# A change to a kernel

A Trainium2 kernel in raw Bass. Each change is traced through the code before it is run; then its result is given, and at the end why.

## The inputs

The reference program's inputs, by name, type and shape:

~~~text
x: float32 [1250, 1024]
src: int32 [40000]
dst: int32 [40000]
L0_gnn_W1: float32 [1024, 1500]
L0_gnn_b1: float32 [1500]
L0_gnn_W2: float32 [1500, 1024]
L0_gnn_b2: float32 [1024]
L0_ffn_W: float32 [1024, 1024]
L0_ffn_Wp: float32 [256, 1024]
L0_ffn_bp: float32 [256]
L0_ffn_sim: float32 [256, 4]
L0_ffn_temp: float32 [1]
L0_ffn_Wd0: float32 [1, 1024]
L0_ffn_Wu0: float32 [1024, 1]
L0_ffn_Wd1: float32 [2, 1024]
L0_ffn_Wu1: float32 [1024, 2]
L0_ffn_Wd2: float32 [4, 1024]
L0_ffn_Wu2: float32 [1024, 4]
L0_ffn_Wd3: float32 [8, 1024]
L0_ffn_Wu3: float32 [1024, 8]
~~~

## The kernel

This version passes the check below. Parts that the changes do not touch are left out, as marked.

~~~python
from contextlib import ExitStack
from math import sqrt
import numpy as np
import concourse.bass as bass
from concourse import mybir
ALU = mybir.AluOpType
ACT = mybir.ActivationFunctionType
F32 = mybir.dt.float32
F16 = mybir.dt.float16
I32 = mybir.dt.int32
AX_X = mybir.AxisListType.X
P = 128
N = 1250
D = 1024
MID = 1500
E = 40000
PROJ = 256
RANKS = (1, 2, 4, 8)
NEXP = len(RANKS)
R = sum(RANKS)
PD = PROJ + R
CLAMP_MAX = float(np.log(1.0 / 0.01))
NT = -(-N // P)
FT = D // P
MT = -(-MID // P)
W = 32
NWIN = NT * P // W
WPT = P // W
KEYS = NT * W
NCH = -(-E // P)
CG = -(-NCH // P)
CROWS = CG * P
DSPLIT = [(0, 417), (417, 417), (834, 416)]
MIDP = MT * P
HALF = MIDP // 2
GP = 96
X_SCALE = 1024.0
T1_SCALE = 8.0
KG = 4
KRING = 16
SRING = 32
SLOTS = MT + 1
def rows(t, n):
    return min(P, n - t * P)
def window_slots():
    out = []
    for w in range(NWIN):
        u0, u1 = (min(1.0, sqrt(v * W / N)) for v in (w, w + 1))
        p = u1 - u0
        out.append(int(E * p + 5 * sqrt(E * p * (1 - p)) + P - 2) // P + 1)
    return out
WSLOTS = window_slots()
WFIRST = [sum(WSLOTS[:w]) for w in range(NWIN + 1)]
NSLOT = WFIRST[NWIN]
assert NSLOT <= 512
NG = -(-NSLOT // KG)
NBLK = -(-NSLOT // P)
REST_WINS = [w for w in range(NWIN) if P * WSLOTS[w] + 1 > 2048]
REST_TILES = 1 + max(REST_WINS) // WPT
assert REST_WINS == list(range(WPT * REST_TILES))
FSLOT = 24
NF = -(-NSLOT // FSLOT)
AHEAD = 5
def feature_pieces(i):
    out, c, end = [], i * FSLOT, min((i + 1) * FSLOT, NSLOT)
    while c < end:
        n = min(end - c, P - c % P)
        out.append((c // P, c % P, n, (c - i * FSLOT) * P))
        c += n
    return out
DEG_AT, ROOT_AT, SCALE_AT, SOURCE_AT, LO_AT = ({NWIN: []} for _ in range(5))
for g in range(NT):
    w0 = WPT * g + WPT + 1
    for table, w in ((DEG_AT, w0), (ROOT_AT, w0 + 1), (SCALE_AT, max(w0 + 3, 18 + g // 3)),
                     (SOURCE_AT, max(w0 + 3, 19 + 2 * g)), (LO_AT, max(w0 + 5, 22 + 2 * g))):
        table.setdefault(min(w, NWIN), []).append(g)
SQ_A = 8
SQ_AT = {29 + i: (i,) for i in range(SQ_A)}
W1_AT = {f: range(3 * (f - 2), min(3 * (f - 1), 2 * FT)) for f in range(2, FT)}
W2_AT = {7: (0, 1, 2), 8: (3, 4, 5), 9: (6, 7, 8), 10: (9, 10), 11: (11,)}
def build(nc, x, src_rows, dst_rows, ranges, line, member, W1, b1, W2, b2, WT, WpdT, bp, simT, temp, WuT, out):
    with ExitStack() as ctx:
        def sb(name, shape, dt):
            return ctx.enter_context(nc.sbuf_tensor(name, shape, dt))
        def sem(name):
            return ctx.enter_context(nc.semaphore(name))
        adj = sb("adj", [P, NT, NT * P], F16)
        arena2 = sb("arena2", [P, 2 * NT * D + NT * NT * P], F16)
        arena3 = sb("arena3", [P, SLOTS * 2048], F16)
        arena4 = sb("arena4", [P, 2 * NT * D], F16)
        class Carve:
            def __init__(self, arena, size):
                self.arena, self.at, self.size = arena, 0, size
            def take(self, n, dt=F16):
                words = n * (2 if dt != F16 else 1)
                v = self.arena[:, self.at:self.at + words]
                self.at += words
                assert self.at <= self.size, (self.at, self.size)
                return v if dt == F16 else v.bitcast(dt)
        A2, A3, A4 = 2 * NT * D + NT * NT * P, SLOTS * 2048, 2 * NT * D
        c = Carve(arena2, A2)
        xs_hi = c.take(NT * D).rearrange("p (t f) -> p t f", t=NT)
        xs_lo = c.take(NT * D).rearrange("p (t f) -> p t f", t=NT)
        adj_rest = c.take(NT * NT * P).rearrange("p (t d) -> p t d", t=NT)
# ... lines 105 to 111 left out
        x_raw = c.take(NT * D, F32).rearrange("p (t f) -> p t f", t=NT)
# ... lines 113 to 175 left out
        def col(n):
            used_cols[0] += n
            assert used_cols[0] <= 176
            return cols[:, used_cols[0] - n:used_cols[0]]
        cmin, cmax, bcol, badc = col(CG), col(CG), col(2), col(2)
        xsum, xss, nmean, rstd = col(NT), col(NT), col(NT), col(NT)
        sdeg, isd, xscale, xbias = col(NT), col(NT), col(NT), col(NT)
# ... lines 183 to 187 left out
        def sm(n):
            used_small[0] += n
            assert used_small[0] <= 320
            return small[:, used_small[0] - n:used_small[0]]
# ... lines 192 to 197 left out
        stats, mv, lnr = sm(12), sm(2), sm(4)
        W1_, B1_, T1_, W2_, H_, PD_, WW_, WU_ = range(8)
        Z_, G_ = B1_, T1_
        C_H, C_P, C_B, C_L = range(4)
# ... lines 202 to 205 left out
        bank = [ctx.enter_context(nc.psum_tensor(f"bank{i}", [P, 512], F32)) for i in range(8)]
        rest_dram = nc.dram_tensor("adj_rest_dram", (P, NT * NT * P), F16, kind="Internal").ap()
        S = {}
        class Sems:
            def __getitem__(self, name):
                if name not in S:
                    S[name] = sem(name)
                return S[name]
        S_ = Sems()
        x_in = [sem(f"x_in{t}") for t in range(NT)]
# ... lines 216 to 220 left out
            def __init__(self, eng, s):
                self.eng, self.s, self.n = eng, S_[s], 0
            def __call__(self, ins):
                self.n += 1
                ins.then_inc(self.s, 1)
                self.eng.wait_ge(self.s, self.n)
# ... lines 227 to 239 left out
        def stage_freed(eng, i):
            if loads[i][0] == "sq":
                eng.wait_ge(S_["stage_sq"], squares[i + 1])
            else:
                eng.wait_ge(S_["stage_lo"], i + 1 - squares[i + 1])
        def places(a, k, c0):
            if a == "W1":
                v = arena3[:, :].rearrange("p (s h k n) -> p s h k n", s=SLOTS, h=2, k=FT)
                q = slice(1 + c0 // P, 1 + (c0 + HALF) // P)
                return v[:, q, 0, k, :], v[:, q, 1, k, :], W1_
            if a == "W2":
                return w2_slot[k][:, 0, :], w2_slot[k][:, 1, :], W2_
            if a == "Wpd":
                return wpd_hi[:, k, :], wpd_lo[:, k, :], PD_
            return w_hi[:, k, :], w_lo[:, k, :], WW_
        NCONST = 17
        block = ctx.enter_context(nc.Block())
        @block.sync
        def _(sp):
# ... lines 259 to 263 left out
            for t in range(NT):
                m = rows(t, N)
                sp.dma_start(x_raw[0:m, t, :], x[t * P:t * P + m, :]).then_inc(x_in[t], 16)
            for i, (kind, a, k, c0, n) in enumerate(loads):
                if i >= 2:
# ... lines 269 to 273 left out
        def _(gp):
# ... lines 275 to 289 left out
                gp.memset(o, v).then_inc(S_["consts"], 1)
            gp.wait_ge(S_["consts"], NCONST - 1)
            gp.memset(eps_c, 1e-5).then_inc(S_["consts"], 1)
            gp.dma_start(b1c, b1).then_inc(S_["b1_in"], 16)
            gp.memset(feat_rows, 1.0).then_inc(S_["feat_ones"], 1)
            gp.wait_ge(S_["feat_ones"], 1)
            rest_f32 = adj_rest.rearrange("p t d -> p (t d)").bitcast(F32)
            gp.memset(rest_f32, 0.0).then_inc(S_["rest_zero"], 1)
            gp.wait_ge(S_["flag_set"], 1)
            bad = gp.value_load(flag_i[0:1, 0:1], min_val=0, max_val=2 * NWIN)
            with gp.If(bad == 0):
                for i in range(NF):
                    if i >= 2:
                        gp.wait_ge(S_["score_made"], FSLOT // KG * (i - 1))
                    for b, r0, n, at in feature_pieces(i):
                        gp.wait_ge(S_["feat_out"], b + 1)
                        for k in range(3):
                            gp.dma_start(feat_rows[k:k + 1, i % 2, at:at + n * P], feat_blk[r0:r0 + n, b, k, :])\
                                .then_inc(feat_in[i % 2], 16)
                gp.wait_ge(S_["rest_made"], len(REST_WINS))
            with gp.Else():
                gp.wait_ge(S_["rest_made"], NWIN)
            gp.wait_ge(S_["rest_zero"], 1)
            gp.dma_start(rest_dram, adj_rest.rearrange("p t d -> p (t d)")).then_inc(S_["spilled"], 16)
            gp.wait_ge(S_["t1_lo"], 3 * FT)
            gp.dma_start(row_bc[:, 0:D], b2.partition_broadcast(P)).then_inc(S_["b2_in"], 16)
            gp.wait_ge(S_["z_mm"], NT)
            for t in range(NT):
                m = rows(t, N)
# ... lines 319 to 322 left out
            for t in range(NT):
                m = rows(t, N)
                gp.wait_ge(xr_in[t], 16)
                gp.tensor_tensor(x2[0:m, t, :], x2[0:m, t, :], row_bc[0:m, 0:D], ALU.add).then_inc(S_["x2_b"], 1)
            gp.wait_ge(S_["x2_b"], NT)
            gp.dma_start(sim_bc[:], simT.partition_broadcast(P)).then_inc(S_["sim_in"], 16)
# ... lines 329 to 343 left out
        def _(dve):
            V = nc.vector
# ... lines 346 to 361 left out
            V.tensor_tensor(feat[:, :, 0, :], sq_i, src_i, ALU.subtract)
            V.tensor_scalar(keys[:, 1], win_i, float(KEYS), None, ALU.mult).then_inc(S_["keys_ready"], 1)
            dve.wait_ge(S_["range_done"], 1)
            q = slice(0, NWIN)
# ... lines 366 to 385 left out
            def scale_source(g, link):
                dve.wait_ge(S_["sdeg_done"], g + 1)
                V.tensor_scalar(sdeg[:, g:g + 1], sdeg[:, g:g + 1], 1.0, None, ALU.max)
                link(V.tensor_scalar(degv[:, g:g + 1], degv[:, g:g + 1], 1.0, None, ALU.max))
                invert_root(sdeg[:, g:g + 1], degv[:, g:g + 1], isd[:, g:g + 1], ntmp, link)
                link(V.scalar_tensor_tensor(xscale[:, g:g + 1], isd[:, g:g + 1], X_SCALE, rstd2[:, g:g + 1],
                                            ALU.mult, ALU.mult))
                V.tensor_tensor(xbias[:, g:g + 1], xscale[:, g:g + 1], nmean[:, g:g + 1], ALU.mult)\
                    .then_inc(S_["isd_done"], 1)
            def source_lo(g):
                m = rows(g, N)
                dve.wait_ge(S_["xhi_made"], g + 1)
                V.tensor_tensor(xs_lo[0:m, g, :], x_raw[0:m, g, :], xs_hi[0:m, g, :], ALU.subtract)\
                    .then_inc(S_["xlo_made"], 1)
            def invert_root(root, square, out, tmp, link):
                link(V.reciprocal(out, root))
                link(V.tensor_tensor(tmp, out, out, ALU.mult))
                link(V.tensor_tensor(tmp, tmp, square, ALU.mult))
                link(V.tensor_scalar(tmp, tmp, -0.5, 1.5, ALU.mult, ALU.add))
                link(V.tensor_tensor(out, out, tmp, ALU.mult))
            def invert_std(link):
                dve.wait_ge(S_["x_std"], 1)
                link(V.tensor_scalar(xss, xss, 1.0 / D, 1e-5, ALU.mult, ALU.add))
                invert_root(rstd, xss, rstd2, xsum, link)
            def short_path():
                link = Link(dve, "link_fast")
                dve.wait_ge(S_["turned"], 1)
                V.tensor_copy(key_col[:, 0:NSLOT], bank[4][:, 0:NSLOT]).then_inc(S_["turned_used"], 1)
                dve.wait_ge(S_["turned_used"], 1)
                for w in range(NWIN):
                    for n in range(WFIRST[w], WFIRST[w + 1]):
                        if n % KG == 0 and n >= KRING:
                            dve.wait_ge(S_["key_used"], (n - KRING) // KG + 1)
                        ins = V.tensor_scalar(key_hot[:, n % KRING, :], iota16[:], float(KEYS * w),
                                              key_col[:, n:n + 1], ALU.add, ALU.is_equal)
                        if n % KG == KG - 1 or n == NSLOT - 1:
                            ins.then_inc(S_["key_made"], 1)
                    if w == 13:
                        invert_std(link)
                    for g in SCALE_AT.get(w, ()):
                        scale_source(g, link)
                    for g in LO_AT.get(w, ()):
                        source_lo(g)
                for g in SCALE_AT[NWIN]:
                    scale_source(g, link)
                    if g >= 1 and g - 1 in LO_AT[NWIN]:
                        source_lo(g - 1)
                source_lo(NT - 1)
            def long_path():
                link = Link(dve, "link_slow")
                for i, c in enumerate((key_col, src_col)):
                    dve.wait_ge(S_["turned"], i + 1)
                    V.tensor_copy(c[:, 0:CROWS], bank[4 + i][:, 0:CROWS]).then_inc(S_["turned_used"], 1)
                dve.wait_ge(S_["turned_used"], 2)
                with dve.Fori(0, NWIN) as w:
                    with dve.Fori(0, NCH) as c:
                        dve.wait_ge(S_["slow_used"], w * NCH + c + 1)
                        V.tensor_scalar(src_hot[:, 0, :], iota16[:, 0:P], src_col[:, bass.ds(c, 1)], None, ALU.is_equal)
                        V.tensor_scalar(key_hot[:, 0, :], iota16[:], win_key[:, bass.ds(w, 1)],
                                        key_col[:, bass.ds(c, 1)], ALU.add, ALU.is_equal)\
                            .then_inc(S_["slow_made"], 1)
                invert_std(link)
                for g in range(NT):
                    scale_source(g, link)
                for g in range(NT):
                    source_lo(g)
            bad = dve.value_load(flag_i[0:1, 0:1], min_val=0, max_val=2 * NWIN)
            with dve.If(bad == 0):
                short_path()
            with dve.Else():
                long_path()
            link(V.tensor_scalar(xss, sdeg, 45.0, None, ALU.is_gt))
            V.tensor_reduce(bigc[:, 0:1], xss, AX_X, ALU.max).then_inc(S_["big_col"], 1)
            for j in range(3):
                if j == 2:
# ... lines 461 to 468 left out
            def pow2(cs, link):
                link(V.tensor_scalar(bound[:, cs], bound[:, cs], 1e-30, None, ALU.max))
                link(V.tensor_scalar(ipw.bitcast(I32)[:, cs], bound.bitcast(I32)[:, cs], 0x7F800000, None,
                                     ALU.bitwise_and))
                link(V.tensor_scalar(pw.bitcast(I32)[:, cs], ipw.bitcast(I32)[:, cs], -1.0, float(268 << 23),
                                     ALU.mult, ALU.add))
                link(V.tensor_scalar(ipw.bitcast(I32)[:, cs], ipw.bitcast(I32)[:, cs], float(-(14 << 23)), None,
                                     ALU.add))
            def split_lo(i):
                kind, a, k, c0, n = loads[i]
                m = rows(k, nrows[a])
                dve.wait_ge(S_["stage_hi"], i + 1 - squares[i + 1])
                hi, lo, p = places(a, k, c0)
                src = stage[0:m, i % 2, 0:n]
                if a == "W1":
                    src = src.rearrange("p (s n) -> p s n", n=P)
                V.scalar_tensor_tensor(lo[0:m], src, pw[0:m, p:p + 1], hi[0:m], ALU.mult, ALU.subtract)\
                    .then_inc(S_["stage_lo"], 1)
            def norms_ready(n):
                dve.wait_ge(S_["norm_done"], n)
            def t1_val(i):
                f, (n0, n) = i // 3, DSPLIT[i % 3]
                if i % 3 == 0:
                    dve.wait_ge(S_["t1_mm"], f + 1)
                if i == 0:
                    dve.wait_ge(S_["bcast_used"], 3)
                if i >= 2:
                    dve.wait_ge(S_["t1_lo"], i - 1)
                V.tensor_tensor(val[:, i % 2, 0:n], bank[3 * (f % 2) + i % 3][:, 0:n], row_bc[:, n0:n0 + n], ALU.mult)\
                    .then_inc(S_["t1_val"], 1)
            def t1_lo(i):
                f, (n0, n) = i // 3, DSPLIT[i % 3]
                dve.wait_ge(S_["t1_hi"], i + 1)
                V.tensor_tensor(t1T[1][:, f, n0:n0 + n], val[:, i % 2, 0:n], t1T[0][:, f, n0:n0 + n], ALU.subtract)\
                    .then_inc(S_["t1_lo"], 1)
# ... lines 504 to 527 left out
            for mt in range(MT):
                m = rows(mt, MID)
                for j in range(3):
                    i, (n0, n) = 3 * mt + j, DSPLIT[j]
                    dve.wait_ge(S_["h_hi"], i + 1)
                    V.tensor_tensor(hT[1][0:m, mt, n0:n0 + n], val[0:m, i % 2, 0:n], hT[0][0:m, mt, n0:n0 + n],
                                    ALU.subtract).then_inc(S_["h_lo"], 1)
                if mt == 6:
                    norms_ready(3)
# ... lines 537 to 550 left out
            for t in range(NT):
                m = rows(t, N)
                for j in range(2):
                    i = 2 * t + j
                    dve.wait_ge(S_["z_hi"], i + 1)
                    V.tensor_tensor(z[1][0:m, t, j * 512:(j + 1) * 512], val[0:m, i % 2, :],
                                    z[0][0:m, t, j * 512:(j + 1) * 512], ALU.subtract).then_inc(S_["z_lo"], 1)
            norms_ready(5)
            link(V.tensor_copy(bound[:, PD_:WW_ + 1], norms[:, PD_:WW_ + 1]))
# ... lines 560 to 565 left out
            def x2_tile(t):
# ... lines 567 to 578 left out
                link(ins)
                V.bn_aggr(mv[0:m, :], stats[0:m, :].rearrange("p (a b) -> p a b", a=2)).then_inc(S_["ln_var"], 1)
                dve.wait_ge(S_["ln_std"], t + 1)
                link(V.tensor_scalar(mv[0:m, 1:2], mv[0:m, 1:2], 1e-5, None, ALU.add))
# ... lines 583 to 586 left out
            def yT_lo_tile(t):
                m = rows(t, N)
                for j in range(2):
                    dve.wait_ge(S_["yt_hi"], 2 * t + j + 1)
                    V.tensor_tensor(yT_lo[:, 4 * j:4 * j + 4, t * P:t * P + m],
                                    bank[6 + j][:, :].rearrange("p (k d) -> p k d", k=4)[:, :, 0:m],
                                    yT_hi[:, 4 * j:4 * j + 4, t * P:t * P + m], ALU.subtract)\
                        .then_inc(S_["yt_lo"], 1)
# ... lines 595 to 614 left out
            for t in range(NT):
# ... lines 616 to 620 left out
                V.scalar_tensor_tensor(pr[t % 2][0:m, :], b[0:m, 0:PROJ], coef[0:m, C_P:C_P + 1], bp_bc[0:m, :],
                                       ALU.mult, ALU.add).then_inc(S_["p_val"], 1)
                V.tensor_scalar(down[0:m, t, :], b[0:m, PROJ:PD], coef[0:m, C_P:C_P + 1], None, ALU.mult)\
                    .then_inc(S_["p_used"], 1)
# ... lines 625 to 634 left out
            def each(v):
                return v.unsqueeze(2).to_broadcast([P, NT, NEXP])
# ... lines 637 to 641 left out
            link(V.tensor_reduce(gmax, logit, AX_X, ALU.max))
            V.tensor_tensor(logit, logit, each(gmax), ALU.subtract).then_inc(S_["exp_in"], 1)
            dve.wait_ge(S_["exp_out"], 1)
            link(V.tensor_reduce(gsum, ex, AX_X, ALU.add))
# ... lines 646 to 663 left out
            link(V.tensor_copy(g_rows[:, :, 0:R], gated))
            V.tensor_tensor(g_rows[:, :, 64:64 + R], gated, g_rows[:, :, 0:R], ALU.subtract).then_inc(S_["g_made"], 1)
            norms_ready(6)
            link(V.tensor_copy(bound[:, WU_:WU_ + 1], norms[:, WU_:WU_ + 1]))
# ... lines 668 to 670 left out
            link(V.tensor_copy(wu[0:GP, :], wu_raw[0:GP, :]))
            V.tensor_tensor(wu[32:64, :], wu_raw[32:64, :], wu[32:64, :], ALU.subtract).then_inc(S_["wu_done"], 1)
            dve.wait_ge(S_["gt_mm"], 1)
            for j in range(2):
# ... lines 675 to 677 left out
            for t in range(NT):
# ... lines 679 to 683 left out
                for j in range(2):
                    V.scalar_tensor_tensor(res[t % 2][0:m, j * 512:(j + 1) * 512], bank[q + j][0:m, :],
                                           coef[0:m, C_B:C_B + 1], x2[0:m, t, j * 512:(j + 1) * 512],
                                           ALU.mult, ALU.add).then_inc(S_["res_half"], 1)
                dve.wait_ge(S_["res_half"], 2 * t + 2)
                for j in range(2):
# ... lines 690 to 694 left out
        def _(act):
            A = nc.scalar.activation
            link = Link(act, "link_a")
            last_note = [None]
            def note_free():
                if last_note[0]:
                    act.wait_ge(S_[last_note[0][0]], last_note[0][1])
            def noted(name, value):
                last_note[0] = (name, value)
            def x_stats(t, link):
                m = rows(t, N)
                act.wait_ge(x_in[t], 16)
                if t == 0:
                    act.wait_ge(S_["consts"], NCONST)
                link(A(junk[0:m, :], x_raw[0:m, t, :], ACT.Copy, accum_out=xsum[0:m, t:t + 1]))
                link(A(nmean[0:m, t:t + 1], xsum[0:m, t:t + 1], ACT.Copy, scale=-1.0 / D))
                link(A(junk[0:m, :], x_raw[0:m, t, :], ACT.Square, bias=nmean[0:m, t:t + 1],
                       accum_out=xss[0:m, t:t + 1]))
            def x_std():
                A(rstd, xss, ACT.Sqrt, bias=eps_c, scale=1.0 / D).then_inc(S_["x_std"], 1)
            def square(i):
                kind, a, k, c0, n = loads[i]
                m = rows(k, nrows[a])
                ss = {"W1": w1_ss, "W2": w2_ss, "W": w_ss, "Wpd": wpd_ss}[a]
                q = 2 * k + c0 // HALF if a == "W1" else k
                act.wait_ge(stage_in[i % 2], 16 * (i // 2 + 1))
                note_free()
                A(junk[0:m, 0:n], stage[0:m, i % 2, 0:n], ACT.Square, accum_out=ss[0:m, q:q + 1])\
                    .then_inc(S_["stage_sq"], 1)
                noted("stage_sq", squares[i + 1])
            def add_up(q, v):
                note_free()
                last_note[0] = None
                return A(junk[:, 0:v.shape[1]], v, ACT.Copy, accum_out=sums[:, q:q + 1])
            def norm(n, q0, q1):
                act.wait_ge(S_["norm_sum"], n)
                A(norms[:, q0:q1], bank[7][:, 0:q1 - q0], ACT.Sqrt).then_inc(S_["norm_done"], 1)
            def split_hi(i):
                kind, a, k, c0, n = loads[i]
                m = rows(k, nrows[a])
                act.wait_ge(stage_in[i % 2], 16 * (i // 2 + 1))
                hi, lo, p = places(a, k, c0)
                src = stage[0:m, i % 2, 0:n]
                if a == "W1":
                    src = src.rearrange("p (s n) -> p s n", n=P)
                A(hi[0:m], src, ACT.Copy, scale=pw[0:m, p:p + 1]).then_inc(S_["stage_hi"], 1)
            def degree_root(g):
                act.wait_ge(S_["deg_done"], g + 1)
                A(degv[:, g:g + 1], bank[7][:, g:g + 1], ACT.Copy)
                A(sdeg[:, g:g + 1], bank[7][:, g:g + 1], ACT.Sqrt).then_inc(S_["sdeg_done"], 1)
            def source(g, link):
                m = rows(g, N)
                act.wait_ge(S_["isd_done"], g + 1)
                link(A(x_raw[0:m, g, :], x_raw[0:m, g, :], ACT.Identity, bias=xbias[0:m, g:g + 1],
                       scale=xscale[0:m, g:g + 1]))
                A(xs_hi[0:m, g, :], x_raw[0:m, g, :], ACT.Copy).then_inc(S_["xhi_made"], 1)
            def take(w, j=None):
                act.wait_ge(S_["win_done"], w + 1)
                b = bank[w % WPT if j is None else j]
                A(adj[:, :, bass.ds(w * W, W)], b[:, 0:KEYS].rearrange("p (t d) -> p t d", t=NT), ACT.Copy)\
                    .then_inc(S_["adj_made"], 1)
            def take_rest(w, j=None):
                act.wait_ge(S_["sub_done"], w + 1)
                b = bank[w % WPT if j is None else j]
                A(adj_rest[:, :, bass.ds(w * W, W)], b[:, 0:KEYS].rearrange("p (t d) -> p t d", t=NT), ACT.Copy)\
                    .then_inc(S_["rest_made"], 1)
            act.wait_ge(S_["flag_set"], 1)
            bad = act.value_load(flag_i[0:1, 0:1], min_val=0, max_val=2 * NWIN)
            with act.If(bad == 0):
                flink = Link(act, "link_fast_a")
                def source_hots(g):
                    n = min(KG, NSLOT - KG * g)
                    if g * KG >= SRING:
                        act.wait_ge(S_["key_used"], g - SRING // KG + 1)
                    act.wait_ge(S_["score_made"], g + 1)
                    q = KG * g % SRING
                    A(src_hot[:, q:q + n, :].rearrange("p s n -> p (s n)"), bank[5 + g % 2][:, 0:n * P], ACT.Relu)\
                        .then_inc(S_["src_made"], 1)
                for b in range(NBLK):
                    m = rows(b, NSLOT)
                    act.wait_ge(S_["feat_mm"], b + 1)
                    A(feat_blk[0:m, b].rearrange("p k e -> p (k e)"), bank[b][0:m, 0:3 * P], ACT.Copy)\
                        .then_inc(S_["feat_out"], 1)
                for g in range(AHEAD):
                    source_hots(g)
                for w in range(NWIN):
                    for n in range(WFIRST[w], WFIRST[w + 1]):
                        if n % KG == 0 and n // KG + AHEAD < NG:
                            source_hots(n // KG + AHEAD)
                    take(w)
                    if w - 1 in REST_WINS:
                        act.wait_ge(S_["rest_zero"], 1)
                        take_rest(w - 1)
                    if w < NT:
                        x_stats(w, flink)
                    if w == NT:
                        x_std()
                    for i in SQ_AT.get(w, ()):
                        square(i)
                    for g in ROOT_AT.get(w, ()):
                        degree_root(g)
                    for g in SOURCE_AT.get(w, ()):
                        source(g, flink)
                for g in ROOT_AT[NWIN]:
                    degree_root(g)
                for g in SOURCE_AT[NWIN]:
                    source(g, flink)
                note_free()
            with act.Else():
                last_note[0] = None
                slink = Link(act, "link_slow_a")
                act.wait_ge(S_["rest_zero"], 1)
                with act.Fori(0, NT) as g:
                    for j in range(WPT):
                        take(WPT * g + j, j)
                        take_rest(WPT * g + j, j)
                for t in range(NT):
                    x_stats(t, slink)
                x_std()
                for i in range(SQ_A):
                    square(i)
                for g in range(NT):
                    degree_root(g)
                for g in range(NT):
                    source(g, slink)
                note_free()
            last_note[0] = None
            for j in range(3):
                act.wait_ge(S_["bcast_made"], j + 1)
                n = min(512, NT * P - 512 * j)
                A(row_bc[:, 512 * j:512 * j + n], bank[6 + j % 2][:, 0:n], ACT.Copy, scale=T1_SCALE / X_SCALE)\
                    .then_inc(S_["bcast_used"], 1)
            for i in range(SQ_A, 2 * FT):
                square(i)
            link(add_up(W1_, w1_ss))
# ... lines 830 to 855 left out
            for mt in range(MT):
# ... lines 857 to 861 left out
                for j in range(3):
# ... lines 863 to 865 left out
                    A(val[0:m, i % 2, 0:n], bank[3 * (mt % 2) + j][0:m, 0:n], ACT.Relu, bias=b1s[0:m, mt:mt + 1],
                      scale=coef[0:m, C_H:C_H + 1]).then_inc(S_["h_val"], 1)
                    act.wait_ge(S_["h_val"], i + 1)
                    A(hT[0][0:m, mt, n0:n0 + n], val[0:m, i % 2, 0:n], ACT.Copy).then_inc(S_["h_hi"], 1)
# ... lines 870 to 919 left out
            def yT_hi_tile(t):
                m = rows(t, N)
                for j in range(2):
                    act.wait_ge(S_["yt_mm"], 2 * t + j + 1)
                    A(yT_hi[:, 4 * j:4 * j + 4, t * P:t * P + m],
                      bank[6 + j][:, :].rearrange("p (k d) -> p k d", k=4)[:, :, 0:m], ACT.Copy)\
                        .then_inc(S_["yt_hi"], 1)
            npd = [i for i, l in enumerate(loads) if l[0] == "split" and l[1] == "Wpd"]
            for t in range(NT):
                m = rows(t, N)
                act.wait_ge(S_["ln_var"], t + 1)
                A(lnr[0:m, 0:1], mv[0:m, 1:2], ACT.Sqrt, bias=eps_c[0:m, :]).then_inc(S_["ln_std"], 1)
                act.wait_ge(S_["ln_coef"], t + 1)
                if t == 0:
# ... lines 934 to 936 left out
                A(val[0:m, :, :].rearrange("p a b -> p (a b)"), x2[0:m, t, :], ACT.Identity, bias=lnr[0:m, 3:4],
                  scale=lnr[0:m, 2:3]).then_inc(S_["y_made"], 1)
                if t >= 1:
                    yT_hi_tile(t - 1)
# ... lines 941 to 975 left out
        def _(pe):
            T = nc.tensor
# ... lines 978 to 991 left out
            def close_window(j, t):
                T.matmul(bank[j][:, bass.ds(t * W, W)], ident16[:], ident16[:, j * W:(j + 1) * W],
                         start=False, stop=True, skip_group_check=True).then_inc(S_["win_done"], 1)
            def open_window(j):
                T.matmul(bank[j][:, 0:W], ident16[:], zero16[:], start=True, stop=False, skip_group_check=True)
            def subtract(w, j):
                pe.wait_ge(S_["adj_made"], w + 1)
                T.matmul(bank[j][:, 0:KEYS], minus16[:], adj[:, :, bass.ds(w * W, W)], start=False, stop=True,
                         skip_group_check=True).then_inc(S_["sub_done"], 1)
            def degrees(g, parts):
                if len(parts) == 2:
                    pe.wait_ge(S_["rest_made"], WPT * (g + 1))
                else:
                    pe.wait_ge(S_["adj_made"], WPT * (g + 1))
                if g:
                    pe.wait_ge(S_["sdeg_done"], g)
                for i, a in enumerate(parts):
                    for t in range(NT):
                        ins = T.matmul(bank[7][:, g:g + 1], a[:, t, g * P:(g + 1) * P], ones16[:, 0:1],
                                       start=(i == 0 and t == 0), stop=(i == len(parts) - 1 and t == NT - 1))
                ins.then_inc(S_["deg_done"], 1)
            pe.wait_ge(S_["flag_set"], 1)
            bad = pe.value_load(flag_i[0:1, 0:1], min_val=0, max_val=2 * NWIN)
            with pe.If(bad == 0):
                def gather_features(b):
                    m = rows(b, NSLOT)
                    for j in range(CG):
                        ins = T.matmul(bank[b][0:m, 0:3 * P], pick_slot[:, j, b * P:b * P + m],
                                       feat[:, j].rearrange("p k e -> p (k e)"), start=(j == 0), stop=(j == CG - 1))
                    ins.then_inc(S_["feat_mm"], 1)
                feat_count = [0, 0]
                def scores(g):
                    i = KG * g // FSLOT
                    if KG * g % FSLOT == 0:
                        feat_count[i % 2] += 3 * len(feature_pieces(i))
                        pe.wait_ge(feat_in[i % 2], 16 * feat_count[i % 2])
                    if g >= 2:
                        pe.wait_ge(S_["src_made"], g - 1)
                    for c in range(KG * g, min(KG * g + KG, NSLOT)):
                        q = c % KG * P
                        f = (c - i * FSLOT) * P
                        ins = T.matmul(bank[5 + g % 2][:, q:q + P], feat_rows[:, i % 2, f:f + P], line16[:],
                                       start=True, stop=True)
                    ins.then_inc(S_["score_made"], 1)
# ... lines 1036 to 1049 left out
                for w in range(NWIN):
                    j = w % WPT
                    if w >= WPT:
                        pe.wait_ge(S_["adj_made"], w - WPT + 1)
                        if w - WPT in REST_WINS:
                            pe.wait_ge(S_["rest_made"], w - WPT + 1)
                    for n in range(WFIRST[w], WFIRST[w + 1]):
                        if n % KG == 0:
                            if n // KG + AHEAD < NG:
                                scores(n // KG + AHEAD)
                            pe.wait_ge(S_["src_made"], n // KG + 1)
                            pe.wait_ge(S_["key_made"], n // KG + 1)
                        ins = T.matmul(bank[j][:, 0:KEYS], src_hot[:, n % SRING, :], key_hot[:, n % KRING, :],
                                       start=(n == WFIRST[w]), stop=False, skip_group_check=True)
                        if n % KG == KG - 1:
                            ins.then_inc(S_["key_used"], 1)
                    close_window(j, w // WPT)
                    if w - 1 in REST_WINS:
                        subtract(w - 1, (w - 1) % WPT)
                    for g in DEG_AT.get(w, ()):
                        degrees(g, (adj, adj_rest) if g < REST_TILES else (adj,))
                for g in DEG_AT[NWIN]:
                    degrees(g, (adj,))
                pe.wait_ge(S_["rest_zero"], 1)
                pe.wait_ge(S_["adj_made"], NWIN)
                pe.wait_ge(S_["rest_made"], len(REST_WINS))
            with pe.Else():
                pe.wait_ge(S_["keys_ready"], 1)
# ... lines 1078 to 1085 left out
                def slow_windows(g):
                    for j in range(WPT):
                        w = WPT * g + j
                        open_window(j)
                        with pe.Fori(0, NCH) as c:
                            pe.wait_ge(S_["slow_made"], w * NCH + c + 1)
                            T.matmul(bank[j][:, 0:KEYS], src_hot[:, 0, :], key_hot[:, 0, :], start=False, stop=True,
                                     skip_group_check=True).then_inc(S_["slow_used"], 1)
                        close_window(j, g)
                        subtract(w, j)
                slow_windows(0)
                with pe.Fori(1, NT) as g:
                    pe.wait_ge(S_["rest_made"], WPT * g)
                    slow_windows(g)
                for g in range(NT):
                    degrees(g, (adj, adj_rest))
                pe.wait_ge(S_["rest_made"], NWIN)
            def norm_mm(n, q0, q1):
                pe.wait_ge(S_["norm_in"], n)
                if n == 1:
                    pe.wait_ge(S_["bcast_used"], 3)
                else:
                    pe.wait_ge(S_["norm_done"], n - 1)
                T.matmul(bank[7][:, 0:q1 - q0], ones[:], sums[:, q0:q1], start=True, stop=True)\
                    .then_inc(S_["norm_sum"], 1)
            def t1_group(f, t, last=False):
                m = rows(t, N)
                for p, xp in enumerate((xs_hi, xs_lo)):
                    for j, (n0, n) in enumerate(DSPLIT):
                        ins = T.matmul(bank[3 * (f % 2) + j][:, 0:n], xp[0:m, t, f * P:(f + 1) * P],
                                       adj[0:m, t, n0:n0 + n], start=(t == 0 and p == 0), stop=(last and p == 1),
                                       skip_group_check=True)
                return ins
            def t1_rest(f):
                with pe.If(big > 0):
                    for t in range(NT):
                        m = rows(t, N)
                        for xp in (xs_hi, xs_lo):
                            for j, (n0, n) in enumerate(DSPLIT):
                                T.matmul(bank[3 * (f % 2) + j][:, 0:n], xp[0:m, t, f * P:(f + 1) * P],
                                         adj_rest[0:m, t, n0:n0 + n], start=False, stop=False, skip_group_check=True)
            big = None
            for f in range(FT):
                if f >= 2:
                    pe.wait_ge(S_["t1_val"], 3 * (f - 1))
                for t in range(NT):
                    if f == 0:
                        pe.wait_ge(S_["xlo_made"], t + 1)
                    if t == NT - 1:
                        if f == 0:
# ... lines 1136 to 1173 left out
            for t in range(NT):
# ... lines 1175 to 1179 left out
                for k in range(MT):
                    K = rows(k, MID)
# ... lines 1182 to 1193 left out
            def turn(t):
                m = rows(t, N)
                pe.wait_ge(S_["y_made"], t + 1)
                for j in range(2):
                    if t >= 1:
                        pe.wait_ge(S_["yt_lo"], 2 * (t - 1) + j + 1)
                    for i in range(4):
                        k = 4 * j + i
                        ins = T.transpose(bank[6 + j][:, i * P:i * P + m], val[0:m, k // 4, i * P:(i + 1) * P],
                                          ident[0:m, 0:m])
                    ins.then_inc(S_["yt_mm"], 1)
            def conv2(t, s, a, first, last):
                m, K = rows(t, N), rows(s, N)
                for p in range(2):
                    for j in range(2):
                        ins = T.matmul(bank[2 * (t % 3) + j][0:m, :], a[0:K, s, t * P:t * P + m],
                                       z[p][0:K, s, j * 512:(j + 1) * 512], start=(first and p == 0),
                                       stop=(last and p == 1), skip_group_check=True)
                return ins
            pe.wait_ge(S_["norm_done"], 5)
            for t in range(NT):
                if t < 3:
                    pe.wait_ge(S_["z_val"], 2 * (NT - 2 + min(t, 2)) if t else 2 * NT - 4)
                else:
                    pe.wait_ge(S_["x2_done"], t - 2)
# ... lines 1219 to 1230 left out
            def project(t):
                m = rows(t, N)
                b = bank[(t + 2) % 6]
                pe.wait_ge(S_["x2_done"], min(NT, 8 + t // 2))
                if t >= 6:
                    pe.wait_ge(S_["p_used"], t - 5)
                pe.wait_ge(S_["yt_lo"], 2 * t + 2)
                for k in range(FT):
                    for q, (yp, wp) in enumerate(((yT_hi, wpd_hi), (yT_hi, wpd_lo), (yT_lo, wpd_hi))):
                        ins = T.matmul(b[0:m, 0:PD], yp[:, k, t * P:t * P + m], wp[:, k, :],
                                       start=(k == 0 and q == 0), stop=(k == FT - 1 and q == 2))
                ins.then_inc(S_["p_mm"], 1)
# ... lines 1243 to 1276 left out
def square_line():
    l = np.arange(P)
    out = np.zeros((P, P), np.float16)
    out[0], out[1], out[2], out[3], out[4] = -1, -1, 2 * l, -(l * l // 16 * 16), 1 - l * l % 16
    return out
def slot_members():
    out = np.zeros((NWIN + 1, NSLOT), np.float16)
    for w in range(NWIN):
        out[w, WFIRST[w]:WFIRST[w + 1]] = 1
        out[NWIN, WFIRST[w]:WFIRST[w + 1]] = np.arange(WSLOTS[w])
    return out
def kernel(**inputs):
# ... lines 1289 to 1311 left out
    args = [nc.dram_tensor("in_" + k, v.shape, mybir.dt.from_np(v.dtype), kind="ExternalInput").ap()
            for k, v in arrays.items()]
    o = nc.dram_tensor("out", (N, D), F32, kind="ExternalOutput").ap()
# ... lines 1315 to 1318 left out
~~~

## The check

Each version is built for the chip and then run in the instruction-level simulator with its race detector on. The run must end, and the outputs must be finite and agree with the reference within bounds. A version can fail by a data race, a semaphore race, a deadlock, NaN or inf, wrong values, a read of memory that it has not written, or a refusal by the build. The simulator fills memory that was never written with NaN and refuses most reads of bytes that still belong to an earlier tile. The race detector takes semaphore waits and drains, with what follows from them, as order. Queue order serves between TensorE's matmuls and transposes, except in the row-tile case below; on another engine it does not order a compute instruction's write after an earlier compute instruction's read, whatever the distance. It also counts as data races, when nothing orders them, two engines on one PSUM bank and 32-partition quadrant, reads included; two matmuls from different row tiles of one tiling mode into one bank and quadrant; and two Pool instructions in which different Q7 cores both read or both write the same 16 partitions, the cores being counted from each operand's start partition. A wait on an engine's compute instruction covers its earlier compute instructions. Most reads of SBUF or PSUM bytes last written under another tensor's name are refused, padding included.

## Change 1, to the kernel above

~~~diff
--- before.py
+++ after.py
@@ -68,14 +68,26 @@
         out.append((c // P, c % P, n, (c - i * FSLOT) * P))
         c += n
     return out
-DEG_AT, ROOT_AT, SCALE_AT, SOURCE_AT, LO_AT = ({NWIN: []} for _ in range(5))
-for g in range(NT):
-    w0 = WPT * g + WPT + 1
-    for table, w in ((DEG_AT, w0), (ROOT_AT, w0 + 1), (SCALE_AT, max(w0 + 3, 18 + g // 3)),
-                     (SOURCE_AT, max(w0 + 3, 19 + 2 * g)), (LO_AT, max(w0 + 5, 22 + 2 * g))):
-        table.setdefault(min(w, NWIN), []).append(g)
-SQ_A = 8
-SQ_AT = {29 + i: (i,) for i in range(SQ_A)}
+def by_group(pairs):
+    out = {NG: []}
+    for group, item in pairs:
+        out.setdefault(min(group, NG), []).append(item)
+    return out
+def tile_ends(tiles, later):
+    return [(WFIRST[WPT * g + WPT] // KG + later, g) for g in tiles]
+ACT_STATS = 7
+STATS_AT = by_group((2 + 2 * t, t) for t in range(ACT_STATS))
+BN_AT = by_group((6 + 4 * (t - ACT_STATS), t) for t in range(ACT_STATS, NT))
+STD_AT, INVERT_AT = 20, 23
+DEG_AT = by_group(tile_ends(range(NT), 3))
+ROOT_AT = by_group(tile_ends(range(NT), 4))
+SCALE_AT = by_group(tile_ends(range(NT), 9))
+HI_AT = by_group(tile_ends(range(NT), 8))
+LO_AT = {}
+for group, g in tile_ends(range(NT), 10):
+    LO_AT.setdefault(min(NF - 1, group // (FSLOT // KG) + 1), []).append(g)
+SQ_A = 4
+SQ_AT = by_group((70 + 8 * i, i) for i in range(SQ_A))
 W1_AT = {f: range(3 * (f - 2), min(3 * (f - 1), 2 * FT)) for f in range(2, FT)}
 W2_AT = {7: (0, 1, 2), 8: (3, 4, 5), 9: (6, 7, 8), 10: (9, 10), 11: (11,)}
 def build(nc, x, src_rows, dst_rows, ranges, line, member, W1, b1, W2, b2, WT, WpdT, bp, simT, temp, WuT, out):
@@ -293,6 +305,11 @@
             gp.dma_start(b1c, b1).then_inc(S_["b1_in"], 16)
             gp.memset(feat_rows, 1.0).then_inc(S_["feat_ones"], 1)
             gp.wait_ge(S_["feat_ones"], 1)
+            def source_lo(g):
+                m = rows(g, N)
+                gp.wait_ge(S_["xhi_made"], g + 1)
+                gp.tensor_tensor(xs_lo[0:m, g, :], x_raw[0:m, g, :], xs_hi[0:m, g, :], ALU.subtract)\
+                    .then_inc(S_["xlo_made"], 1)
             rest_f32 = adj_rest.rearrange("p t d -> p (t d)").bitcast(F32)
             gp.memset(rest_f32, 0.0).then_inc(S_["rest_zero"], 1)
             gp.wait_ge(S_["flag_set"], 1)
@@ -306,9 +323,13 @@
                         for k in range(3):
                             gp.dma_start(feat_rows[k:k + 1, i % 2, at:at + n * P], feat_blk[r0:r0 + n, b, k, :])\
                                 .then_inc(feat_in[i % 2], 16)
+                    for g in LO_AT.get(i, ()):
+                        source_lo(g)
                 gp.wait_ge(S_["rest_made"], len(REST_WINS))
             with gp.Else():
                 gp.wait_ge(S_["rest_made"], NWIN)
+                for g in range(NT):
+                    source_lo(g)
             gp.wait_ge(S_["rest_zero"], 1)
             gp.dma_start(rest_dram, adj_rest.rearrange("p t d -> p (t d)")).then_inc(S_["spilled"], 16)
             gp.wait_ge(S_["t1_lo"], 3 * FT)
@@ -390,19 +411,25 @@
                 invert_root(sdeg[:, g:g + 1], degv[:, g:g + 1], isd[:, g:g + 1], ntmp, link)
                 link(V.scalar_tensor_tensor(xscale[:, g:g + 1], isd[:, g:g + 1], X_SCALE, rstd2[:, g:g + 1],
                                             ALU.mult, ALU.mult))
-                V.tensor_tensor(xbias[:, g:g + 1], xscale[:, g:g + 1], nmean[:, g:g + 1], ALU.mult)\
-                    .then_inc(S_["isd_done"], 1)
-            def source_lo(g):
+                link(V.tensor_tensor(xbias[:, g:g + 1], xscale[:, g:g + 1], nmean[:, g:g + 1], ALU.mult))
                 m = rows(g, N)
-                dve.wait_ge(S_["xhi_made"], g + 1)
-                V.tensor_tensor(xs_lo[0:m, g, :], x_raw[0:m, g, :], xs_hi[0:m, g, :], ALU.subtract)\
-                    .then_inc(S_["xlo_made"], 1)
+                V.tensor_scalar(x_raw[0:m, g, :], x_raw[0:m, g, :], xscale[0:m, g:g + 1], xbias[0:m, g:g + 1],
+                                ALU.mult, ALU.add).then_inc(S_["xval_made"], 1)
             def invert_root(root, square, out, tmp, link):
                 link(V.reciprocal(out, root))
                 link(V.tensor_tensor(tmp, out, out, ALU.mult))
                 link(V.tensor_tensor(tmp, tmp, square, ALU.mult))
                 link(V.tensor_scalar(tmp, tmp, -0.5, 1.5, ALU.mult, ALU.add))
                 link(V.tensor_tensor(out, out, tmp, ALU.mult))
+            def x_stats(t, link):
+                m = rows(t, N)
+                dve.wait_ge(x_in[t], 16)
+                for j in range(2):
+                    ins = V.bn_stats(stats[0:m, 6 * j:6 * j + 6], x_raw[0:m, t, j * 512:(j + 1) * 512])
+                link(ins)
+                link(V.bn_aggr(mv[0:m, :], stats[0:m, :].rearrange("p (a b) -> p a b", a=2)))
+                V.tensor_scalar(nmean[0:m, t:t + 1], mv[0:m, 0:1], -1.0, None, ALU.mult)
+                V.tensor_scalar(xss[0:m, t:t + 1], mv[0:m, 1:2], float(D), None, ALU.mult).then_inc(S_["bn_made"], 1)
             def invert_std(link):
                 dve.wait_ge(S_["x_std"], 1)
                 link(V.tensor_scalar(xss, xss, 1.0 / D, 1e-5, ALU.mult, ALU.add))
@@ -414,23 +441,21 @@
                 dve.wait_ge(S_["turned_used"], 1)
                 for w in range(NWIN):
                     for n in range(WFIRST[w], WFIRST[w + 1]):
+                        if n % KG == 0:
+                            for t in BN_AT.get(n // KG, ()):
+                                x_stats(t, link)
+                            if n // KG == INVERT_AT:
+                                invert_std(link)
+                            for g in SCALE_AT.get(n // KG, ()):
+                                scale_source(g, link)
                         if n % KG == 0 and n >= KRING:
                             dve.wait_ge(S_["key_used"], (n - KRING) // KG + 1)
                         ins = V.tensor_scalar(key_hot[:, n % KRING, :], iota16[:], float(KEYS * w),
                                               key_col[:, n:n + 1], ALU.add, ALU.is_equal)
                         if n % KG == KG - 1 or n == NSLOT - 1:
                             ins.then_inc(S_["key_made"], 1)
-                    if w == 13:
-                        invert_std(link)
-                    for g in SCALE_AT.get(w, ()):
-                        scale_source(g, link)
-                    for g in LO_AT.get(w, ()):
-                        source_lo(g)
-                for g in SCALE_AT[NWIN]:
+                for g in SCALE_AT[NG]:
                     scale_source(g, link)
-                    if g >= 1 and g - 1 in LO_AT[NWIN]:
-                        source_lo(g - 1)
-                source_lo(NT - 1)
             def long_path():
                 link = Link(dve, "link_slow")
                 for i, c in enumerate((key_col, src_col)):
@@ -444,11 +469,11 @@
                         V.tensor_scalar(key_hot[:, 0, :], iota16[:], win_key[:, bass.ds(w, 1)],
                                         key_col[:, bass.ds(c, 1)], ALU.add, ALU.is_equal)\
                             .then_inc(S_["slow_made"], 1)
+                for t in range(ACT_STATS, NT):
+                    x_stats(t, link)
                 invert_std(link)
                 for g in range(NT):
                     scale_source(g, link)
-                for g in range(NT):
-                    source_lo(g)
             bad = dve.value_load(flag_i[0:1, 0:1], min_val=0, max_val=2 * NWIN)
             with dve.If(bad == 0):
                 short_path()
@@ -711,6 +736,7 @@
                 link(A(junk[0:m, :], x_raw[0:m, t, :], ACT.Square, bias=nmean[0:m, t:t + 1],
                        accum_out=xss[0:m, t:t + 1]))
             def x_std():
+                act.wait_ge(S_["bn_made"], NT - ACT_STATS)
                 A(rstd, xss, ACT.Sqrt, bias=eps_c, scale=1.0 / D).then_inc(S_["x_std"], 1)
             def square(i):
                 kind, a, k, c0, n = loads[i]
@@ -742,11 +768,9 @@
                 act.wait_ge(S_["deg_done"], g + 1)
                 A(degv[:, g:g + 1], bank[7][:, g:g + 1], ACT.Copy)
                 A(sdeg[:, g:g + 1], bank[7][:, g:g + 1], ACT.Sqrt).then_inc(S_["sdeg_done"], 1)
-            def source(g, link):
+            def source_hi(g):
                 m = rows(g, N)
-                act.wait_ge(S_["isd_done"], g + 1)
-                link(A(x_raw[0:m, g, :], x_raw[0:m, g, :], ACT.Identity, bias=xbias[0:m, g:g + 1],
-                       scale=xscale[0:m, g:g + 1]))
+                act.wait_ge(S_["xval_made"], g + 1)
                 A(xs_hi[0:m, g, :], x_raw[0:m, g, :], ACT.Copy).then_inc(S_["xhi_made"], 1)
             def take(w, j=None):
                 act.wait_ge(S_["win_done"], w + 1)
@@ -779,26 +803,28 @@
                     source_hots(g)
                 for w in range(NWIN):
                     for n in range(WFIRST[w], WFIRST[w + 1]):
-                        if n % KG == 0 and n // KG + AHEAD < NG:
-                            source_hots(n // KG + AHEAD)
+                        if n % KG == 0:
+                            g = n // KG
+                            if g + AHEAD < NG:
+                                source_hots(g + AHEAD)
+                            for t in STATS_AT.get(g, ()):
+                                x_stats(t, flink)
+                            if g == STD_AT:
+                                x_std()
+                            for t in ROOT_AT.get(g, ()):
+                                degree_root(t)
+                            for t in HI_AT.get(g, ()):
+                                source_hi(t)
+                            for i in SQ_AT.get(g, ()):
+                                square(i)
                     take(w)
                     if w - 1 in REST_WINS:
                         act.wait_ge(S_["rest_zero"], 1)
                         take_rest(w - 1)
-                    if w < NT:
-                        x_stats(w, flink)
-                    if w == NT:
-                        x_std()
-                    for i in SQ_AT.get(w, ()):
-                        square(i)
-                    for g in ROOT_AT.get(w, ()):
-                        degree_root(g)
-                    for g in SOURCE_AT.get(w, ()):
-                        source(g, flink)
-                for g in ROOT_AT[NWIN]:
-                    degree_root(g)
-                for g in SOURCE_AT[NWIN]:
-                    source(g, flink)
+                for t in ROOT_AT[NG]:
+                    degree_root(t)
+                for t in HI_AT[NG]:
+                    source_hi(t)
                 note_free()
             with act.Else():
                 last_note[0] = None
@@ -808,7 +834,7 @@
                     for j in range(WPT):
                         take(WPT * g + j, j)
                         take_rest(WPT * g + j, j)
-                for t in range(NT):
+                for t in range(ACT_STATS):
                     x_stats(t, slink)
                 x_std()
                 for i in range(SQ_A):
@@ -816,7 +842,7 @@
                 for g in range(NT):
                     degree_root(g)
                 for g in range(NT):
-                    source(g, slink)
+                    source_hi(g)
                 note_free()
             last_note[0] = None
             for j in range(3):
@@ -1057,6 +1083,8 @@
                         if n % KG == 0:
                             if n // KG + AHEAD < NG:
                                 scores(n // KG + AHEAD)
+                            for g in DEG_AT.get(n // KG, ()):
+                                degrees(g, (adj, adj_rest) if g < REST_TILES else (adj,))
                             pe.wait_ge(S_["src_made"], n // KG + 1)
                             pe.wait_ge(S_["key_made"], n // KG + 1)
                         ins = T.matmul(bank[j][:, 0:KEYS], src_hot[:, n % SRING, :], key_hot[:, n % KRING, :],
@@ -1066,9 +1094,7 @@
                     close_window(j, w // WPT)
                     if w - 1 in REST_WINS:
                         subtract(w - 1, (w - 1) % WPT)
-                    for g in DEG_AT.get(w, ()):
-                        degrees(g, (adj, adj_rest) if g < REST_TILES else (adj,))
-                for g in DEG_AT[NWIN]:
+                for g in DEG_AT[NG]:
                     degrees(g, (adj,))
                 pe.wait_ge(S_["rest_zero"], 1)
                 pe.wait_ge(S_["adj_made"], NWIN)
~~~

### Trace

1. Diff, in order.
- Window-indexed schedule tables become tables indexed by slot group (four slots each), `LO_AT` by feature piece, with SQ_A 8 to 4.
- Pool gains `source_lo` (reads `x_raw`, `xs_hi`; writes `xs_lo`; waits `xhi_made`; increments `xlo_made`), called in both branches.
- DVE: `scale_source` writes `x_raw` and increments `xval_made`. A DVE `x_stats` uses `stats`, `mv`, `nmean`, `xss`, `bn_made`. Calls move inside the slot loop.
- ACT: `x_std` waits `bn_made`, `source_hi` waits `xval_made`, calls move to group positions.
- PE: `degrees` (bank 7, `deg_done`) moves from after a window's `close_window`/`subtract` to inside the slot loop, before that group's matmuls.

2. Constants. NT=10, NWIN=40, WPT=4, KG=4. `int(E*p + 5*sqrt(E*p*(1-p)) + 126)//128 + 1`:
- w=0: p=0.16, 6400+366.6+126=6892, giving 54.
- w=1: p=0.06627, 2651+249+126=3026, giving 24.
- w=2: p=0.05085, 2034+220+126=2380, giving 19.
- w=3: p=0.04287, 1715+202.6+126=2043.5, giving 16.
- w=4: p=0.03777, 1511+190.6+126=1827, giving 15.

So WFIRST[4]=113 and WFIRST[5]=128. 16*128+1=2049 exceeds 2048 and 15*128+1 does not, so REST_WINS=[0,1,2,3] and REST_TILES=1, which agrees with the assert. Continuing, WFIRST[8], [12], ... are 167, 209, 246, 280, 312, 341, 369, 397, 418. NSLOT=418, NG=105, NF=18.

3. Tables. Tile ends in groups are 28, 41, 52, 61, 70, 78, 85, 92, 99, 104. DEG: 31, 44, 55, 64, 73, 81, 88, 95, 102, NG. ROOT is one later, HI is 36, 49, 60, 69, 78, 86, 93, 100, NG, NG, and SCALE is one after HI. LO piece indices: 7, 9, 11, 12, 14, 15, 16, 17, 17, 17.

4. HI precedes SCALE by a group: can ACT at group 36 wait for DVE work that needs ACT? DVE reaches group 37 after writing group 36, which waits `key_used` of 36-4+1=33. ACT at 36 has already passed `source_hots(41)`, whose `score_made` 42 comes from PE at its group 36, so `key_used` is 36 by then. `scale_source(0)` needs `sdeg_done` 1, issued by ACT at group 32. No cycle here, provided `deg_done` arrives.

5. Pool `source_lo(0)` after piece 7: does it block pieces that its own producer needs? Piece 7 holds groups 42 to 47, and ACT at 36 needs scores only through 41. In general HI group h must be at most 6i: 36≤42, 49≤54, 60≤66, 69≤72, 78≤84, 86≤90, 93≤96, 100≤102. At i=17 every piece is issued already. This closes.

6. PE `degrees(0)` at group 31, that is n=124. The loop is `for n in range(WFIRST[w], WFIRST[w + 1])`, and 124 lies in 113..127, so w=4. The call passes `(adj, adj_rest) if g < REST_TILES`, hence two parts, and the function begins `pe.wait_ge(S_["rest_made"], WPT * (g + 1))`, which is 4. Who makes the fourth increment in the fast branch? Only `take_rest(3)`, called by ACT under `if w - 1 in REST_WINS` after `take(w)` with w=4.
- `take(4)` waits `win_done` ≥ 5, incremented by `close_window(0, 1)` of window 4.
- `take_rest(3)` waits `sub_done` ≥ 4, incremented by `subtract(3, 3)`.
- On PE both stand after window 4's slot loop: `close_window(j, w // WPT)`, then `if w - 1 in REST_WINS: subtract(w - 1, ...)`.

PE therefore waits at n=124 for something that it issues itself only after n=127.

7. Could `rest_made` reach 4 otherwise? At that point PE has run `subtract` after windows 1, 2 and 3, for windows 0, 1 and 2: `sub_done`=3 and `rest_made` at most 3. Sequencer waits are taken in program order, so nothing later on PE can pass. Rounding does not rescue it: with WFIRST[4] anywhere in 112..115 the group is still 31, and 15 slots keep WFIRST[5] above 124. Before the change, tile 0 stood at w0=5, after `subtract(3)`. The old order supplied the missing edge. This is a cycle on every schedule of the fast branch.

8. Other tiles take one part and wait `adj_made`. Tile 1 at group 44 (n=176) needs `adj_made` 8. `take(7)` needs window 7 closed at slot 167, already behind PE. ACT reaches `take(7)` needing scores only to group 46, all issued when PE is at group 41, before its `degrees(1)`. The last tile falls after the loop. These close.

9. DVE `x_stats`: `mv` is read by two unlinked `tensor_scalar`s. The next tile's `bn_aggr` follows `link(ins)` on `bn_stats`, whose wait covers the earlier reads. `stats` is rewritten only after the linked `bn_aggr`. ACT's `x_stats` reads of `x_raw` precede `x_std`, which `invert_std` awaits before any DVE write of `x_raw`. `x_std` reads the DVE columns after `bn_made` 3. Whether `consts` is awaited on DVE before these writes stands in lines left out.

10. Pool `tensor_tensor` reads and writes SBUF only with all three operands starting at partition 0, so each core keeps its own 16 partitions; the Trainium skill's GPSIMD page bars only PSUM. `xlo_made` still totals 10 in each branch, which meets `pe.wait_ge(S_["xlo_made"], t + 1)`.

11. Which branch runs depends on `flag_i`. The slow branch calls `degrees` after all windows and escapes the cycle. The slot counts carry a five-sigma margin for a square-root edge distribution, which suggests that ordinary inputs take the fast branch. The forecast is a stall: PE at `rest_made` ≥ 4, ACT at `take(4)` on `win_done` ≥ 5, then DVE on `key_used` and Pool on its own waits. No race or wrong value is found ahead of it.

Verdict before the run: it deadlocks (chance of passing: 4 in 100).

### Result

The version deadlocked.

~~~text
DeadlockException: Deadlock detected!
simulate(): machine quiescent with 54 timeline(s) still parked — deadlock:
  core 0 I-2741: parked on SemWait { wait: SyncWait { sync_type: semaphore, id: 221, ant_name: Some("win_done"), wait_mode: sem_ge_imm, wait_value: Some(5), wait_reg: None }, receive_overhead_ns: 8 }
  core 0 I-330: parked on SemWait { wait: SyncWait { sync_type: semaphore, id: 140, ant_name: Some("xhi_made"), wait_mode: sem_ge_imm, wait_value: Some(1), wait_reg: None }, receive_overhead_ns: 35 }
  core 0 I-4590: parked on SemWait { wait: SyncWait { sync_type: semaphore, id: 142, ant_name: Some("rest_made"), wait_mode: sem_ge_imm, wait_value: Some(4), wait_reg: None }, receive_overhead_ns: 29 }
[cut]
~~~

## Trying a fix

Steps 6 and 7 found it: I-4590 is `degrees(0)` awaiting `rest_made` 4, I-2741 is `take(4)` awaiting `win_done` 5, and I-330 is Pool's `source_lo(0)` awaiting `xhi_made` 1. Tile 0 must be summed after `subtract(3, 3)`, so from group 32. The message is cut after these.

~~~diff
--- before.py
+++ after.py
@@ -80,5 +80,5 @@
 BN_AT = by_group((6 + 4 * (t - ACT_STATS), t) for t in range(ACT_STATS, NT))
 STD_AT, INVERT_AT = 20, 23
-DEG_AT = by_group(tile_ends(range(NT), 3))
+DEG_AT = by_group(tile_ends(range(NT), 4))
 ROOT_AT = by_group(tile_ends(range(NT), 4))
 SCALE_AT = by_group(tile_ends(range(NT), 9))
~~~

Group 32 begins at slot 128 = WFIRST[5], after window 4 is closed and window 3 subtracted, so `rest_made` can reach 4. `degree_root` now shares its group with `degrees`, but PE issues `scores(g + AHEAD)` first and then needs only ACT work from earlier groups. Tile 8 moves to group 103, still below NG. The remaining risk is a fault hidden so far, likely in left-out lines that reuse `x_raw`, now read by Pool. Chance of passing: 82 in 100.

The patched version passed the check.

The run confirms the cure; a chip run was not made. `degrees(0)` now comes at group 32, behind `subtract(3, 3)`. Tiles 1 to 8 also move one group later, which they did not need. `degree_root` now shares its group with `degrees`, so the one group between them is given up. Moving tile 0's entry alone would also do by the code. No fault turned up in left-out lines that reuse `x_raw`.

## Why change 1 failed

The deciding rule comes from the code: an engine's wait needs an increment that does not depend on that engine's later instructions. The earlier kernel kept to it by calling `degrees(0)` at w=5, after `subtract(3)`. A chip taking this branch would hang too, since each engine has its own instruction stream and synchronises only through semaphores, as the Trainium skill's overview page says; not run.

The trace in hindsight. The forecast before the first run was right, and by the real cause. Steps 6 and 7 decided it. The slot counts, WFIRST values and table groups recount correctly.

Step 10 is false in "bars only PSUM": the GPSIMD page also requires a semaphore wait before a Pool instruction reads partitions that a different core wrote in the preceding Pool instruction. Its finding on `source_lo` is not disturbed.

Step 9 left the `consts` wait on DVE to unseen lines, and step 11 inferred the fast branch. The deadlock message supports the fast branch. The patched version keeps the DVE `x_stats` and the Pool `source_lo`, and the check found no fault in either.

To carry over. When work is moved from after a loop or window into its body, list each semaphore value it waits for and trace the increments behind it through the other engines. Every instruction of the waiting engine itself that those increments depend on must stand before the wait at that exact trip. Do so separately for tiles that need an extra producer, such as those that read `adj_rest`.
